# A change to a kernel

A Trainium2 kernel in Tile for eight cores. Each change is traced through the code before it is run; then its result is given, and at the end why.

## The inputs

From the reference program:

~~~python
kernel_name = 'mk_macaron_d1_jaxref_r4_bab598'
_drawn_inputs = setup_float32
def setup_float32(seed: int=0):
    np.random.seed(seed)
    _w = jnp.asarray
    def _L0_attn_setup():
        import jax, jax.numpy as jnp
        import numpy as np
        import math
        HIDDEN = 512
        NUM_HEADS = 16
        HEAD_SIZE = HIDDEN // NUM_HEADS
        BATCH = 2
        SEQ = 512
        key = jax.random.key(0)
        k_x, k_wq, k_bq, k_wo, k_bo = jax.random.split(key, 5)
        scale_in = 1.0 / math.sqrt(HIDDEN)
        return {'x': jax.random.normal(k_x, (BATCH, SEQ, HIDDEN), dtype=jnp.float32), 'Wqkv': jax.random.normal(k_wq, (HIDDEN, 3 * HIDDEN), dtype=jnp.float32) * scale_in, 'bqkv': jax.random.normal(k_bq, (3 * HIDDEN,), dtype=jnp.float32) * 0.01, 'Wo': jax.random.normal(k_wo, (HIDDEN, HIDDEN), dtype=jnp.float32) * scale_in, 'bo': jax.random.normal(k_bo, (HIDDEN,), dtype=jnp.float32) * 0.01}
    _L0_attn_in = _L0_attn_setup()
    def _L0_ffn_setup():
        import jax, jax.numpy as jnp
        import numpy as np
        B, S, D_IN, D_OUT = (4, 512, 512, 512)
        EPS = 1e-10
        key = jax.random.key(0)
        kx, kw, kb = jax.random.split(key, 3)
        x = jax.random.normal(kx, (B, S, D_IN), dtype=jnp.float32)
        weight = jax.random.normal(kw, (D_OUT, D_IN), dtype=jnp.float32) * 0.02
        bias = jax.random.normal(kb, (D_OUT,), dtype=jnp.float32) * 0.02
        return {'x': x, 'weight': weight, 'bias': bias}
    _L0_ffn_in = _L0_ffn_setup()
    _d = {'L0_attn_x': _L0_attn_in['x'], 'L0_attn_Wqkv': _L0_attn_in['Wqkv'], 'L0_attn_bqkv': _L0_attn_in['bqkv'], 'L0_attn_Wo': _L0_attn_in['Wo'], 'L0_attn_bo': _L0_attn_in['bo'], 'L0_ffn_weight': _L0_ffn_in['weight'], 'L0_ffn_bias': _L0_ffn_in['bias']}
    _x0 = _d['L0_attn_x']
    _d['L0_attn_x'] = jax.random.normal(jax.random.fold_in(jax.random.key(0), 1), (4, 1024, 512), dtype=_x0.dtype)
    del _x0
    return _d
def setup_float32(seed=0):
    import zlib
    import numpy as np
    out = dict(_drawn_inputs(seed))
    spreads = {}
    factors = {'L0_attn_bqkv': 5.845, 'L0_attn_bo': 5.996}
    for name, (base, spread) in spreads.items():
        noise = np.random.default_rng([zlib.crc32(name.encode()), seed]).standard_normal(out[name].shape)
        drawn = base * np.exp(spread * noise) if base else spread * noise
        out[name] = jnp.asarray(drawn.astype(out[name].dtype))
    for name, factor in factors.items():
        out[name] = (out[name] * factor).astype(out[name].dtype)
    return out
def setup_inputs():
    return {k: jnp.asarray(v).astype(jnp.bfloat16) for k, v in setup_float32(0).items()}
~~~

## The kernel

This version passes the check below. Lines that stand in the diff are not repeated here, as marked.

~~~python
import math
from concourse import bass, mybir
from concourse.libnrt import (
    PhysicalAddress,
    get_dma_mask_from_physical,
    logical_to_physical_core_id,
)
BF = mybir.dt.bfloat16
F32 = mybir.dt.float32
I32 = mybir.dt.int32
ACTF = mybir.ActivationFunctionType
ALU = mybir.AluOpType
AX = mybir.AxisListType
ENG = mybir.EngineType
D = 512
H = 16
HD = 32
VW = HD + 1
T = 4
LN_EPS = 1e-5
# ... lines 21 to 26 stand in the diff
    pa = PhysicalAddress.from_phys(phys)
    return pa, get_dma_mask_from_physical(arm.pa.phys, phys)
def kernel(tc, ins, outs):
    nc = tc.nc
    x_d = ins["L0_attn_x"]
    wqkv_d = ins["L0_attn_Wqkv"]
    bqkv_d = ins["L0_attn_bqkv"]
    wo_d = ins["L0_attn_Wo"]
    bo_d = ins["L0_attn_bo"]
    wf_d = ins["L0_ffn_weight"]
    bf_d = ins["L0_ffn_bias"]
    out_d = outs[0]
# ... lines 39 to 44 stand in the diff
        warm = cp.tile([128, 1], F32, name="warm")
        nc.vector.memset(warm[:], 0.0)
        ones_bf = cp.tile([128, D], BF, name="ones_bf")
        nc.vector.memset(ones_bf[:], 1.0)
        ones_f = cp.tile([128, 128], F32, name="ones_f")
        nc.vector.memset(ones_f[:], 1.0)
        wf = cp.tile([128, 4, D], BF, name="wf")
        for a in range(2):
            nc.scalar.dma_start(
                out=wf[:, 2 * a:2 * a + 2],
                in_=wf_d.rearrange("(a p) i -> p a i", p=128)[:, 2 * a:2 * a + 2],
            )
        nc.scalar.activation(warm[:], warm[:], ACTF.Exp)
        pid = nc.sync.partition_id()
        xs = cp.tile([128, T, D], BF, name="xs")
        xsrc = x_d.rearrange("(b) (t i g) d -> b g i t d", g=2, i=128)
        xmine = xsrc[bass.ds(pid // 2, 1), bass.ds(pid % 2, 1)].squeeze(0).squeeze(0)
        nc.sync.dma_start(out=xs[:, 0], in_=xmine[:, 0])
        nc.sync.dma_start(out=xs[:, 1:4], in_=xmine[:, 1:4])
        bfr = cp.tile([128, D], BF, name="bfr")
        nc.sync.dma_start(out=bfr[:], in_=bf_d[:].unsqueeze(0).broadcast_to([128, D]))
        wq = cp.tile([128, 4, 3 * D], BF, name="wq")
        wqv = wqkv_d.rearrange("(a p) n -> p a n", p=128)
        nc.sync.dma_start(out=wq[:, :, D:2 * D], in_=wqv[:, :, D:2 * D])
        bq12 = cp.tile([12, 128], BF, name="bq12")
        nc.sync.dma_start(out=bq12[:], in_=bqkv_d.rearrange("(f p) -> f p", p=128))
        for s in (2, 0):
            nc.sync.dma_start(out=wq[:, :, s * D:(s + 1) * D], in_=wqv[:, :, s * D:(s + 1) * D])
        bor = cp.tile([128, D], BF, name="bor")
        wo = cp.tile([128, 4, D], BF, name="wo")
        nc.sync.dma_start(out=wo[:], in_=wo_d.rearrange("(a p) n -> p a n", p=128))
        nc.sync.dma_start(out=bor[:], in_=bo_d[:].unsqueeze(0).broadcast_to([128, D]))
        ident = cp.tile([128, 128], BF, name="ident")
        nc.gpsimd.affine_select(
            out=ident[:], in_=ones_bf[:, 0:128], pattern=[[-1, 128]], compare_op=ALU.is_equal,
            fill=0.0, base=0, channel_multiplier=1,
        )
        masks = cp.tile([128, 2, 2, 64], BF, name="masks")
        for g in range(2):
            for lo, blk, own in ((0, 0, False), (64, 0, True), (0, 1, True), (64, 1, False)):
                nc.gpsimd.affine_select(
                    out=masks[lo:lo + 64, g, blk], in_=ones_bf[lo:lo + 64, 0:64],
                    pattern=[[1, 64]], compare_op=ALU.is_ge, fill=0.0,
                    base=0 if own else g - 1, channel_multiplier=-1,
                )
        ppid = nc.gpsimd.partition_id()
        mask = cp.tile([128, 1, 2, 64], BF, name="mask")
        nc.gpsimd.tensor_copy(out=mask[:], in_=masks[:, bass.ds(ppid % 2, 1)])
        kb = [cp.tile([128, 4, 4, 64], BF, name=f"kb{t}") for t in range(T)]
        vb = [cp.tile([128, 2, H, VW], BF, name=f"vb{t}") for t in range(T)]
        qz = [cp.tile([128, 4, 4, 128], BF, name=f"qz{t}") for t in range(T)]
        ga = [cp.tile([128, 8, D], BF, name=f"ga{t}") for t in range(T)]
        NPT = 4
        pts = [cp.tile([128, 2, 4, 128], BF, name=f"pt{i}") for i in range(NPT)]
        pds = [cp.tile([128, 64 + 1024], BF, name=f"pd{i}") for i in range(NPT)]
        def zero(ap):
            nc.gpsimd.memset(ap.bitcast(F32), 0.0)
        for t in range(T):
            nc.gpsimd.memset(vb[t][0:64, 0, :, HD:VW], 1.0)
            nc.gpsimd.memset(vb[t][64:128, 1, :, HD:VW], 1.0)
# ... lines 105 to 154 stand in the diff
                nc.tensor.matmul(dummy[:], lhsT=ones_bf[:, 0:128], rhs=ones_bf[:], start=True, stop=True)
        keep_warm(6)
        asum = cp.tile([128, 4], F32, name="asum")
        wr = cp.tile([128, 4, 4, 128], BF, name="wr")
        wtT = cp.tile([128, 4, D], BF, name="wtT")
        for a in range(4):
            tp = ps.tile([128, 4, 128], BF, name="tp", tag="mm")
            for i in range(4):
                nc.tensor.transpose(tp[:, i], wf[:, a, i * 128:(i + 1) * 128], ident[:])
            if a != 1:
                nc.vector.tensor_reduce(
                    out=asum[:, a:a + 1], in_=wf[:, a], axis=AX.X, op=ALU.add,
                    apply_absolute_value=True,
                )
            else:
# ... lines 170 to 179 stand in the diff
        inv_n = 1.0 / (D * D)
        nc.vector.tensor_scalar(thr[:, 0:1], scl[:], scalar1=0.5 * inv_n, scalar2=0.5 * W_EPS, op0=ALU.mult, op1=ALU.add)
        nc.vector.tensor_scalar(thr[:, 1:2], scl[:], scalar1=-0.5 * inv_n, scalar2=-0.5 * W_EPS, op0=ALU.mult, op1=ALU.add)
# ... lines 183 to 208 stand in the diff
            sems=3 * T,
        ) as cc:
            ksem, vsem, gsem = cc.sems[0:T], cc.sems[T:2 * T], cc.sems[2 * T:3 * T]
            def to_peer(sem, moves):
                inc = 0
                for arm in tc.SwitchCoreId([ENG.Pool]):
                    pa, mask_ = _target(arm, arm.logical % 8 ^ 1)
                    inc = mask_.bit_count() * len(moves)
                    for dst, src in moves:
                        cc.remote_dma(
                            dst, src, remote_sem=sem, pid=pa.pnc, routing_id=pa.rid,
                            dma_engine_mask=mask_,
# ... lines 221 to 392 stand in the diff
                    if arm.logical % 8 == 0:
                        nc.sync.dma_start(out=dst[:, 0, 0], in_=ob[:])
                        nc.sync.dma_start(out=dst[:, 0, 1], in_=ga[c][:, 1])
# ... lines 396 to 451 stand in the diff
~~~

## The check

Each version is built for the chip and then run in the instruction-level simulator with its race detector on. The run must end, and the outputs must be finite and agree with the reference within bounds. A version can fail by a data race, a semaphore race, a deadlock, NaN or inf, wrong values, a read of memory that it has not written, or a refusal by the build. The simulator fills memory that was never written with NaN and refuses most reads of bytes that still belong to an earlier tile. Tile gives a tile its slot at its first write; tiles of one tag take their slots in the order in which the code first writes them, while other ready work may be reordered; a deadlock over slots is found when the kernel is built.

## Change 1, to the kernel above

~~~diff
--- before.py
+++ after.py
@@ -21,6 +21,62 @@
 W_EPS = 1e-10
 def input_shard_spec():
     return {}
+class _Order:
+    def __init__(self, **slots):
+        self.free = {}
+        self.tasks = []
+        self.events = {}
+        self.slots = {k: [0.0] * n for k, n in slots.items()}
+    def add(self, prio, gen):
+        self.tasks.append([prio, len(self.tasks), gen, None, False])
+    def set(self, name, t):
+        self.events[name] = t
+    def release(self, name, t):
+        self.slots[name].append(t)
+    def _ask(self, task, value):
+        try:
+            task[3] = task[2].send(value)
+        except StopIteration:
+            task[4] = True
+    def run(self):
+        while True:
+            best = None
+            for task in list(self.tasks):
+                if task[4]:
+                    continue
+                if task[3] is None:
+                    self._ask(task, None)
+                while not task[4]:
+                    what = task[3][0]
+                    if what == "wait" and task[3][1] in self.events:
+                        self._ask(task, self.events[task[3][1]])
+                    else:
+                        break
+                if task[4] or task[3][0] == "wait":
+                    continue
+                if task[3][0] == "slot":
+                    have = self.slots[task[3][1]]
+                    if not have:
+                        continue
+                    key = (max(min(have), task[3][2]), task[0], task[1])
+                else:
+                    eng, cost, ready = task[3]
+                    key = (max(ready, self.free.get(eng, 0.0)), task[0], task[1])
+                if best is None or key < best[0]:
+                    best = key, task
+            if best is None:
+                break
+            key, task = best
+            if task[3][0] == "slot":
+                have = self.slots[task[3][1]]
+                have.remove(min(have))
+                self._ask(task, key[0])
+            else:
+                eng, cost, _ = task[3]
+                end = key[0] + cost
+                self.free[eng] = end
+                self._ask(task, end)
+        assert all(t[4] for t in self.tasks), [(t[0], t[3]) for t in self.tasks if not t[4]]
 def _target(arm, rank):
     base = arm.logical - arm.logical % 8
     phys = logical_to_physical_core_id(base + rank, arm.node_id_4, trn_type="TRN2")
@@ -39,6 +95,7 @@
     with (
         tc.sbuf_pool(name="const", bufs=1) as cp,
         tc.sbuf_pool(name="work", bufs=2) as wp,
+        tc.sbuf_pool(name="stat", bufs=4) as sp,
         tc.psum_pool(name="ps", bufs=2) as ps,
         tc.manual_schedule(engines={ENG.PE, ENG.Activation, ENG.DVE, ENG.Pool}),
     ):
@@ -105,50 +162,70 @@
         zero(qz[0][:].rearrange("p f r q -> p (f r q)"))
         for i in range(NPT):
             zero(pds[i][:, 0:512])
+        order = _Order(mm=2, sc=2, pv=1, pt=NPT, pd=NPT)
+        PE, ACT, DVE, POOL = "pe", "act", "dve", "pool"
+        HOP = 150
         act_copy, dve_copy = nc.scalar.copy, nc.vector.tensor_copy
-        def rsqrt(eng, var, tag):
-            v = wp.tile([128, 1], F32, name="rv" + tag)
-            w = wp.tile([128, 1], F32, name="rw" + tag)
-            y = [wp.tile([128, 1], F32, name=f"ry{i}" + tag) for i in range(3)]
-            u = [wp.tile([128, 1], F32, name=f"ru{i}" + tag) for i in range(2)]
+        def rsqrt(which, t, var, tag):
+            eng = nc.vector if which == DVE else nc.gpsimd
+            cost = [70, 70, 70, 190, 130, 190, 130] if which == DVE else [150] * 7
+            v = sp.tile([128, 1], F32, name="rv" + tag)
+            w = sp.tile([128, 1], F32, name="rw" + tag)
+            y = [sp.tile([128, 1], F32, name=f"ry{i}" + tag) for i in range(3)]
+            u = [sp.tile([128, 1], F32, name=f"ru{i}" + tag) for i in range(2)]
+            t = yield which, cost[0], t
             eng.tensor_scalar(v[:], var, scalar1=LN_EPS, scalar2=None, op0=ALU.add)
+            yield which, cost[1], t
             eng.tensor_scalar(w[:], var, scalar1=LN_EPS, scalar2=-0.5, op0=ALU.add, op1=ALU.mult)
-            yield
+            t = yield which, cost[2], t + 125
             eng.tensor_scalar(
                 y[0][:].bitcast(I32), v[:].bitcast(I32), scalar1=-0.5, scalar2=float(0x5F376908),
                 op0=ALU.mult, op1=ALU.add,
             )
-            yield
             for i, c in enumerate((1.5008789, 1.5000006)):
+                t = yield which, cost[3 + 2 * i], t + 125
                 eng.tensor_scalar(u[i][:], y[i][:], scalar1=y[i][:], scalar2=w[:], op0=ALU.mult, op1=ALU.mult)
-                yield
+                t = yield which, cost[4 + 2 * i], t + 125
                 eng.tensor_scalar(y[i + 1][:], u[i][:], scalar1=c, scalar2=y[i][:], op0=ALU.add, op1=ALU.mult)
-                yield
-            return y[2]
-        def normed(eng, src, tag):
-            st = wp.tile([128, 6], F32, name="st" + tag)
-            mv = wp.tile([128, 2], F32, name="mv" + tag)
+            return y[2], t
+        def normed(which, t, src, tag):
+            st = sp.tile([128, 6], F32, name="st" + tag)
+            mv = sp.tile([128, 2], F32, name="mv" + tag)
+            t = yield DVE, 602, t
             nc.vector.bn_stats(st[:], src)
-            yield
+            t = yield DVE, 75, t + 125
             nc.vector.bn_aggr(mv[:], st[:])
-            yield
-            rs = yield from rsqrt(eng, mv[:, 1:2], tag)
-            z = wp.tile([128, D], BF, name="z" + tag)
+            rs, t = yield from rsqrt(which, t + HOP, mv[:, 1:2], tag)
+            z = (sp if tag in "ab" else wp).tile([128, D], BF, name="z" + tag)
+            t = yield DVE, 400, t + HOP
             nc.vector.tensor_scalar(z[:], src, scalar1=mv[:, 0:1], scalar2=rs[:], op0=ALU.subtract, op1=ALU.mult)
-            yield
-            return z
-        def transposed(z, tag, copy):
+            return z, t
+        def transposed(t, z, tag, split=False):
+            s = yield "slot", "mm", t + HOP
+            t = yield PE, 260, s
             tp = ps.tile([128, 4, 128], BF, name="tpz" + tag, tag="mm")
             for i in range(4):
                 nc.tensor.transpose(tp[:, i], z[:, i * 128:(i + 1) * 128], ident[:])
-            zt = wp.tile([128, 4, 128], BF, name="zt" + tag)
-            copy(zt[:], tp[:])
-            return zt
-        def ffn(zt):
-            y = ps.tile([128, D], F32, name="y", tag="mm")
+            zt = (sp if tag in "ab" else wp).tile([128, 4, 128], BF, name="zt" + tag)
+            if split:
+                t1 = yield ACT, 265, t + HOP
+                act_copy(zt[:, 0:2], tp[:, 0:2])
+                t2 = yield DVE, 320, t + HOP
+                dve_copy(zt[:, 2:4], tp[:, 2:4])
+                t = max(t1, t2)
+            else:
+                t = yield ACT, 478, t + HOP
+                act_copy(zt[:], tp[:])
+            order.release("mm", t + HOP)
+            return zt, t
+        def product(t, lhsT, rhs, shape, name):
+            s = yield "slot", "mm", t + HOP
+            t = yield PE, 980, s
+            y = ps.tile(shape, F32, name=name, tag="mm")
+            flat = y[:] if len(shape) == 2 else y[:].rearrange("p h d -> p (h d)")
             for i in range(4):
-                nc.tensor.matmul(y[:], lhsT=zt[:, i], rhs=wtT[:, i], start=i == 0, stop=i == 3)
-            return y
+                nc.tensor.matmul(flat, lhsT=lhsT[:, i], rhs=rhs[:, i], start=i == 0, stop=i == 3)
+            return y, t
         dummy = ps.tile([128, D], F32, name="dummy", tag="sc")
         def keep_warm(n):
             for _ in range(n):
@@ -170,10 +247,11 @@
                 junk = wp.tile([128, D], BF, name="junk")
                 nc.scalar.activation(junk[:], wf[:, a], ACTF.Abs, accum_out=asum[:, a:a + 1])
             nc.scalar.copy(wr[:, :, a, :], tp[:])
-            keep_warm(2)
+            keep_warm(1)
+        keep_warm(2)
         tot_ps = ps.tile([128, 4], F32, name="mm")
         nc.tensor.matmul(tot_ps[:], lhsT=ones_f[:], rhs=asum[:], start=True, stop=True)
-        keep_warm(14)
+        keep_warm(16)
         scl = cp.tile([128, 1], F32, name="scl")
         nc.vector.tensor_reduce(out=scl[:], in_=tot_ps[:], axis=AX.X, op=ALU.add)
         thr = cp.tile([128, 3], F32, name="thr")
@@ -183,26 +261,35 @@
         nc.vector.tensor_scalar(thr[:, 2:3], scl[:], scalar1=0.5 * inv_n, scalar2=None, op0=ALU.mult)
         half = thr[:, 2:3]
         def ternary():
+            t = 0
             for i in range(4):
                 up = wp.tile([128, D], BF, name="up")
                 dn = wp.tile([128, D], BF, name="dn")
                 src = wr[:, i].rearrange("p a b -> p (a b)")
+                yield DVE, 263, t
                 nc.vector.tensor_scalar(up[:], src, scalar1=thr[:, 0:1], scalar2=None, op0=ALU.is_gt)
-                yield
+                t = yield DVE, 263, t
                 nc.vector.tensor_scalar(dn[:], src, scalar1=thr[:, 1:2], scalar2=None, op0=ALU.is_lt)
-                yield
+                t = yield DVE, 335, t + 125
                 nc.vector.tensor_tensor(wtT[:, i], up[:], dn[:], op=ALU.subtract)
-                yield
+                t -= 335
+            order.set("wt", t + 335 + HOP)
         hbf = cp.tile([128, D], F32, name="hbf")
         nc.gpsimd.tensor_scalar(hbf[:], bfr[:], scalar1=0.5, scalar2=None, op0=ALU.mult)
         xb = [cp.tile([128, D], F32, name=f"xb{t}") for t in range(T)]
-        for t in range(2):
-            nc.gpsimd.tensor_tensor(xb[t][:], xs[:, t], hbf[:], op=ALU.add)
         x1 = [cp.tile([128, D], F32, name=f"x1{t}") for t in range(T)]
         x1b = [cp.tile([128, D], F32, name=f"x1b{t}") for t in range(T)]
         bo2 = cp.tile([128, D], F32, name="bo2")
         bvb = cp.tile([128, 4, 128], BF, name="bvb")
         bq = cp.tile([128, 12], F32, name="bq")
+        def pool_early():
+            for t in range(T):
+                f = yield POOL, 1107, 0
+                nc.gpsimd.tensor_tensor(xb[t][:], xs[:, t], hbf[:], op=ALU.add)
+                order.set(f"xb{t}", f + HOP)
+            for t in range(1, T):
+                yield POOL, 1150, 0
+                zero(qz[t][:].rearrange("p f r q -> p (f r q)"))
         with tc.collective(
             replica_groups=[list(range(8))],
             shared_outs=[*(k[:] for k in kb), *(v[:] for v in vb), *(g[:] for g in ga)],
@@ -221,172 +308,232 @@
                         )
                 return inc
             def qkv_bias():
+                s = yield "slot", "mm", 3000
+                t = yield PE, 60, s
                 bp = ps.tile([128, 12], BF, name="bqp", tag="mm")
                 nc.tensor.transpose(bp[:], bq12[:], ident[0:12, 0:12])
+                t = yield DVE, 80, t + HOP
                 nc.vector.tensor_copy(bq[:], bp[:])
-            def out_bias():
+                order.release("mm", t + HOP)
+                order.set("bq", t)
+                t = yield POOL, 550, 9000
                 nc.gpsimd.tensor_copy(out=bvb[:], in_=bq[:, 8:12].unsqueeze(2).broadcast_to([128, 4, 128]))
-                bp = ps.tile([128, D], F32, name="bp", tag="mm")
-                for i in range(4):
-                    nc.tensor.matmul(bp[:], lhsT=bvb[:, i], rhs=wo[:, i], start=i == 0, stop=i == 3)
+                bp, t = yield from product(t, bvb, wo, [128, D], "bp")
+                t = yield DVE, 602, t + HOP
                 nc.vector.tensor_tensor(bo2[:], bp[:], bor[:], op=ALU.add)
-            def head(t):
-                early = t < 2
-                eng = nc.vector if early else nc.gpsimd
-                z = yield from normed(eng, xs[:, t], "a")
-                zt = transposed(z, "a", act_copy)
-                yield
-                y = ffn(zt)
-                nc.vector.scalar_tensor_tensor(x1[t][:], y[:], half, xb[t][:], op0=ALU.mult, op1=ALU.add)
-                yield
-                z = yield from normed(eng, x1[t][:], "b")
-                yield
-                zt = transposed(z, "b", act_copy)
-                yield
+                order.release("mm", t + HOP)
+                order.set("bo", t + HOP)
+            def head(i):
+                early = i < 2
+                z, t = yield from normed(DVE if early else POOL, 0, xs[:, i], "a")
+                zt, t = yield from transposed(t, z, "a")
+                w = yield "wait", "wt"
+                b = yield "wait", f"xb{i}"
+                y, t = yield from product(max(t, w), zt, wtT, [128, D], "y")
+                t = yield DVE, 663, max(b, t + HOP)
+                nc.vector.scalar_tensor_tensor(x1[i][:], y[:], half, xb[i][:], op0=ALU.mult, op1=ALU.add)
+                order.release("mm", t + HOP)
+                order.set(f"x1{i}", t + HOP)
+                z, t = yield from normed(DVE if early else POOL, t + 125, x1[i][:], "b")
+                zt, tz = yield from transposed(t, z, "b")
+                t = yield "slot", "mm", tz + HOP
                 kp = ps.tile([128, 4, 2, 64], F32, name="kp", tag="mm")
                 for f in range(4):
-                    for i in range(4):
+                    t = yield PE, 260, t
+                    for j in range(4):
                         nc.tensor.matmul(
                             kp[:, f].rearrange("p u c -> p (u c)"),
-                            lhsT=wq[:, i, D + f * 128:D + (f + 1) * 128], rhs=zt[:, i],
-                            start=i == 0, stop=i == 3,
+                            lhsT=wq[:, j, D + f * 128:D + (f + 1) * 128], rhs=zt[:, j],
+                            start=j == 0, stop=j == 3,
                         )
-                    yield
-                act_copy(kb[t][:, :, 0:4:3], kp[:])
-                kinc = to_peer(ksem[t], [(kb[t][:, f, p], kb[t][:, f, q]) for f in range(4) for p, q in ((1, 0), (2, 3))])
-                yield
-                vp = ps.tile([128, H, HD], F32, name="vp", tag="mm")
-                for i in range(4):
-                    nc.tensor.matmul(
-                        vp[:].rearrange("p h d -> p (h d)"), lhsT=zt[:, i], rhs=wq[:, i, 2 * D:3 * D],
-                        start=i == 0, stop=i == 3,
-                    )
-                yield
-                act_copy(vb[t][0:64, 0, :, 0:HD], vp[0:64])
-                dve_copy(vb[t][64:128, 1, :, 0:HD], vp[64:128])
-                vinc = to_peer(
-                    vsem[t],
-                    [(vb[t][64:128, 0], vb[t][0:64, 0]), (vb[t][0:64, 1], vb[t][64:128, 1])],
-                )
-                yield
-                if t == 0:
-                    qkv_bias()
+                t = yield ACT, 478, t + HOP
+                act_copy(kb[i][:, :, 0:4:3], kp[:])
+                order.release("mm", t + HOP)
+                order.add(0, exchange_k(i, t + HOP))
+                t = yield "slot", "mm", tz + HOP
                 qp = ps.tile([128, 4, 128], F32, name="qp", tag="mm")
                 for f in range(4):
-                    for i in range(4):
+                    t = yield PE, 260, t
+                    for j in range(4):
                         nc.tensor.matmul(
-                            qp[:, f], lhsT=wq[:, i, f * 128:(f + 1) * 128], rhs=zt[:, i],
-                            start=i == 0, stop=i == 3,
+                            qp[:, f], lhsT=wq[:, j, f * 128:(f + 1) * 128], rhs=zt[:, j],
+                            start=j == 0, stop=j == 3,
                         )
-                    yield
+                order.add(0, queries(i, qp, t + HOP))
+                vp, t = yield from product(tz, zt, wq[:, :, 2 * D:3 * D], [128, H, HD], "vp")
+                t1 = yield ACT, 478, t + HOP
+                act_copy(vb[i][0:64, 0, :, 0:HD], vp[0:64])
+                t2 = yield DVE, 598, t + HOP
+                dve_copy(vb[i][64:128, 1, :, 0:HD], vp[64:128])
+                t = max(t1, t2)
+                order.release("mm", t + HOP)
+                order.add(0, exchange_v(i, t + HOP))
+                yield "wait", "bo"
+                yield POOL, 1217, t
+                nc.gpsimd.tensor_tensor(x1b[i][:], x1[i][:], bo2[:], op=ALU.add)
+                order.set(f"x1b{i}", t + HOP)
+            def queries(i, qp, t):
+                b = yield "wait", "bq"
                 qb = wp.tile([128, 4, 128], BF, name="qb")
+                t = yield DVE, 602, max(t, b)
                 nc.vector.tensor_tensor(
                     qb[:], qp[:], bq[:, 0:4].unsqueeze(2).broadcast_to([128, 4, 128]), op=ALU.add,
                 )
-                yield
+                order.release("mm", t + HOP)
+                t += HOP
                 for r in range(4):
-                    eng.tensor_copy(out=qz[t][32 * r:32 * r + 32, :, r], in_=qb[32 * r:32 * r + 32])
-                    yield
-                cc.wait_inc(ksem[t], kinc, acquire=[kb[t][:, :, 1:3]])
-                cc.wait_inc(vsem[t], vinc, acquire=[vb[t][64:128, 0], vb[t][0:64, 1]])
-                if t == 0:
-                    out_bias()
-                if t + 2 < T:
-                    nc.gpsimd.tensor_tensor(xb[t + 2][:], xs[:, t + 2], hbf[:], op=ALU.add)
-                nc.gpsimd.tensor_tensor(x1b[t][:], x1[t][:], bo2[:], op=ALU.add)
-                if t + 1 < T:
-                    zero(qz[t + 1][:].rearrange("p f r q -> p (f r q)"))
-            pvs = {}
+                    if i < 2:
+                        f = yield DVE, 202, t
+                        nc.vector.tensor_copy(out=qz[i][32 * r:32 * r + 32, :, r], in_=qb[32 * r:32 * r + 32])
+                    else:
+                        f = yield POOL, 550, t
+                        nc.gpsimd.tensor_copy(out=qz[i][32 * r:32 * r + 32, :, r], in_=qb[32 * r:32 * r + 32])
+                order.set(f"q{i}", f + HOP)
+            def exchange_k(i, t):
+                t = yield POOL, 900, t
+                inc = to_peer(ksem[i], [(kb[i][:, f, p], kb[i][:, f, q]) for f in range(4) for p, q in ((1, 0), (2, 3))])
+                t = yield POOL, 100, t + 1800
+                cc.wait_inc(ksem[i], inc, acquire=[kb[i][:, :, 1:3]])
+                order.set(f"k{i}", t + HOP)
+            def exchange_v(i, t):
+                t = yield POOL, 700, t
+                inc = to_peer(
+                    vsem[i],
+                    [(vb[i][64:128, 0], vb[i][0:64, 0]), (vb[i][0:64, 1], vb[i][64:128, 1])],
+                )
+                t = yield POOL, 100, t + 1800
+                cc.wait_inc(vsem[i], inc, acquire=[vb[i][64:128, 0], vb[i][0:64, 1]])
+                order.set(f"v{i}", t + HOP)
+            steps = [(c, tt, f) for c in range(T) for tt in range(c + 1) for f in range(4)]
+            parts = [None] * len(steps)
             count = [0, 0]
-            def scores(step):
-                c, tt, f = step
-                dg = tt == c
-                sc = ps.tile([128, 2, 4, 128], F32, name="sc")
-                k = count[dg]
-                count[dg] += 1
-                lhs = [kb[tt][:, f, 2 * u:2 * u + 2, :].rearrange("p a b -> p (a b)") for u in range(2)]
-                if dg:
-                    half_sc = sc[:, 0, 0:2].rearrange("p a (b q) -> p (a b) q", b=2)
-                    nc.tensor.matmul(half_sc, lhsT=lhs[1], rhs=qz[c][:, f, :, 64:128], start=True, stop=True)
-                    nc.tensor.matmul(sc[:, 1], lhsT=lhs[0], rhs=qz[c][:, f], start=True, stop=True)
-                    pt = pds[k % NPT]
-                    v = pt[:, 64:1088].rearrange("p (b r q) -> p b r q", b=2, r=4)
-                    nc.scalar.activation(v[:, 0, :, 0:64], half_sc, ACTF.Exp, scale=1.0 / math.sqrt(HD))
-                    nc.scalar.activation(v[:, 1], sc[:, 1], ACTF.Exp, scale=1.0 / math.sqrt(HD))
-                else:
-                    for u in range(2):
-                        nc.tensor.matmul(sc[:, u], lhsT=lhs[u], rhs=qz[c][:, f], start=True, stop=True)
-                    pt = pts[k % NPT]
-                    nc.scalar.activation(pt[:], sc[:], ACTF.Exp, scale=1.0 / math.sqrt(HD))
-                return pt
-            def causal(step, pt):
-                if step[0] == step[1]:
-                    v = pt[:, 64:1088].rearrange("p (b r q) -> p b r q", b=2, r=4)[:, :, :, 0:64]
-                    nc.vector.tensor_tensor(
-                        v, v, mask[:, 0].unsqueeze(2).broadcast_to([128, 2, 4, 64]), op=ALU.mult,
-                    )
-            def values(step, pt, first):
-                c, tt, f = step
-                if first:
-                    pvs[c] = [ps.tile([128, 8, VW], F32, name=f"pv{b}", bufs=1) for b in range(2)], [True, True]
-                pv, fresh = pvs[c]
-                bank = f // 2
-                for r in range(4):
-                    h = 4 * f + r
-                    for u in range(2):
-                        if tt == c:
-                            o = 576 + 128 * r if u == 0 else 128 * r
-                            lhs = pt[:, o:o + 128]
-                        else:
-                            lhs = pt[:, u, r]
-                        nc.tensor.matmul(
-                            pv[bank][:, h % 8, :], lhsT=lhs, rhs=vb[tt][:, u, h, :],
-                            start=fresh[bank], stop=tt == c and u == 1, skip_group_check=True,
+            def scores():
+                for k, (c, tt, f) in enumerate(steps):
+                    t = yield "wait", f"q{c}"
+                    t = max(t, (yield "wait", f"k{tt}"))
+                    dg = tt == c
+                    t = yield "slot", "sc", t
+                    t = yield PE, 400 if dg else 500, t
+                    sc = ps.tile([128, 2, 4, 128], F32, name="sc")
+                    lhs = [kb[tt][:, f, 2 * u:2 * u + 2, :].rearrange("p a b -> p (a b)") for u in range(2)]
+                    if dg:
+                        half_sc = sc[:, 0, 0:2].rearrange("p a (b q) -> p (a b) q", b=2)
+                        nc.tensor.matmul(half_sc, lhsT=lhs[1], rhs=qz[c][:, f, :, 64:128], start=True, stop=True)
+                        nc.tensor.matmul(sc[:, 1], lhsT=lhs[0], rhs=qz[c][:, f], start=True, stop=True)
+                    else:
+                        for u in range(2):
+                            nc.tensor.matmul(sc[:, u], lhsT=lhs[u], rhs=qz[c][:, f], start=True, stop=True)
+                    parts[k] = sc
+                    order.set(f"sc{k}", t + HOP)
+            def exps():
+                for k, (c, tt, f) in enumerate(steps):
+                    t = yield "wait", f"sc{k}"
+                    sc = parts[k]
+                    dg = tt == c
+                    t = yield "slot", "pd" if dg else "pt", t
+                    n = count[dg]
+                    count[dg] += 1
+                    t = yield ACT, 742 if dg else 904, t
+                    if dg:
+                        half_sc = sc[:, 0, 0:2].rearrange("p a (b q) -> p (a b) q", b=2)
+                        pt = pds[n % NPT]
+                        v = pt[:, 64:1088].rearrange("p (b r q) -> p b r q", b=2, r=4)
+                        nc.scalar.activation(v[:, 0, :, 0:64], half_sc, ACTF.Exp, scale=1.0 / math.sqrt(HD))
+                        nc.scalar.activation(v[:, 1], sc[:, 1], ACTF.Exp, scale=1.0 / math.sqrt(HD))
+                    else:
+                        pt = pts[n % NPT]
+                        nc.scalar.activation(pt[:], sc[:], ACTF.Exp, scale=1.0 / math.sqrt(HD))
+                    parts[k] = pt
+                    order.release("sc", t + HOP)
+                    order.set(f"exp{k}", t + HOP)
+            def masks_on():
+                for k, (c, tt, f) in enumerate(steps):
+                    t = yield "wait", f"exp{k}"
+                    if tt == c:
+                        t = yield DVE, 340, t
+                        v = parts[k][:, 64:1088].rearrange("p (b r q) -> p b r q", b=2, r=4)[:, :, :, 0:64]
+                        nc.vector.tensor_tensor(
+                            v, v, mask[:, 0].unsqueeze(2).broadcast_to([128, 2, 4, 64]), op=ALU.mult,
                         )
-                        fresh[bank] = False
-            def tail(c):
+                        t += HOP
+                    order.set(f"p{k}", t)
+            def values():
+                for k, (c, tt, f) in enumerate(steps):
+                    t = yield "wait", f"p{k}"
+                    t = max(t, (yield "wait", f"v{tt}"))
+                    if tt == 0 and f == 0:
+                        t = max(t, (yield "slot", "pv", t))
+                        pv, fresh = [ps.tile([128, 8, VW], F32, name=f"pv{b}", bufs=1) for b in range(2)], [True, True]
+                    t = yield PE, 225, t
+                    pt, bank = parts[k], f // 2
+                    for r in range(4):
+                        h = 4 * f + r
+                        for u in range(2):
+                            if tt == c:
+                                o = 576 + 128 * r if u == 0 else 128 * r
+                                lhs = pt[:, o:o + 128]
+                            else:
+                                lhs = pt[:, u, r]
+                            nc.tensor.matmul(
+                                pv[bank][:, h % 8, :], lhsT=lhs, rhs=vb[tt][:, u, h, :],
+                                start=fresh[bank], stop=tt == c and u == 1, skip_group_check=True,
+                            )
+                            fresh[bank] = False
+                    order.release("pd" if tt == c else "pt", t + HOP)
+                    if tt == c and f == 3:
+                        order.add(6 + c, tail(c, pv, t + HOP))
+            def tail(c, pv, t):
                 last = c == T - 1
-                eng = nc.vector if last else nc.gpsimd
-                pv = pvs[c][0]
                 rd = wp.tile([128, 2, 8], F32, name="rd")
                 at = wp.tile([128, H, HD], BF, name="at")
+                t = yield DVE, 230, t
                 for b in range(2):
                     nc.vector.reciprocal(rd[:, b], pv[b][:, :, HD])
+                t = yield DVE, 670, t + 100
                 for b in range(2):
                     nc.vector.tensor_tensor(
                         at[:, 8 * b:8 * b + 8], pv[b][:, :, 0:HD],
                         rd[:, b].unsqueeze(2).broadcast_to([128, 8, HD]), op=ALU.mult,
                     )
-                yield
-                yield
-                att = transposed(at[:].rearrange("p h d -> p (h d)"), "o", act_copy)
-                yield
-                op = ps.tile([128, D], F32, name="op", tag="mm")
-                for i in range(4):
-                    nc.tensor.matmul(op[:], lhsT=att[:, i], rhs=wo[:, i], start=i == 0, stop=i == 3)
+                order.release("pv", t + HOP)
+                att, t = yield from transposed(t, at[:].rearrange("p h d -> p (h d)"), "o", last)
+                b = yield "wait", f"x1b{c}"
+                op, t = yield from product(t, att, wo, [128, D], "op")
                 x2 = wp.tile([128, D], F32, name="x2")
+                t = yield DVE, 602, max(b, t + HOP)
                 nc.vector.tensor_tensor(x2[:], op[:], x1b[c][:], op=ALU.add)
-                yield
-                z = yield from normed(eng, x2[:], "c")
-                x2b = wp.tile([128, D], F32, name="x2b")
-                nc.gpsimd.tensor_tensor(x2b[:], x2[:], hbf[:], op=ALU.add)
-                yield
-                zt = transposed(z, "c", act_copy)
-                yield
-                y = ffn(zt)
-                yield
+                order.release("mm", t + HOP)
+                order.add(7, bias2(c, x2, t + HOP))
+                z, t = yield from normed(DVE if last else POOL, t + 125, x2[:], "c")
+                zt, t = yield from transposed(t, z, "c", last)
+                x2b = yield "wait", f"x2b{c}"
+                y, t = yield from product(t, zt, wtT, [128, D], "y")
                 ob = cp.tile([128, D], BF, name=f"ob{c}")
-                nc.vector.scalar_tensor_tensor(ob[:], y[:], half, x2b[:], op0=ALU.mult, op1=ALU.add)
+                t = yield DVE, 663, t + HOP
+                nc.vector.scalar_tensor_tensor(ob[:], y[:], half, x2bs[c][:], op0=ALU.mult, op1=ALU.add)
+                order.release("mm", t + HOP)
+                order.add(0, gather(c, ob, t + HOP))
+            x2bs = {}
+            def bias2(c, x2, t):
+                t = yield POOL, 1217, t
+                x2bs[c] = wp.tile([128, D], F32, name="x2b")
+                nc.gpsimd.tensor_tensor(x2bs[c][:], x2[:], hbf[:], op=ALU.add)
+                order.set(f"x2b{c}", t + HOP)
+            def gather(c, ob, t):
+                t = yield POOL, 500, t
+                total = 0
                 for arm in tc.SwitchCoreId([ENG.Pool]):
                     me = arm.logical % 8
+                    total = sum(_target(arm, r)[1].bit_count() for r in range(1, 8))
                     if me:
                         pa, m = _target(arm, 0)
                         cc.remote_dma(
                             ga[c][:, me], ob[:], remote_sem=gsem[c], pid=pa.pnc, routing_id=pa.rid,
                             dma_engine_mask=m,
                         )
-                    else:
-                        total = sum(_target(arm, r)[1].bit_count() for r in range(1, 8))
+                yield POOL, 300, t + 3000
+                for arm in tc.SwitchCoreId([ENG.Pool]):
+                    if arm.logical % 8 == 0:
                         cc.wait_inc(gsem[c], total, acquire=[ga[c][:]])
                 dst = out_d.rearrange("b (t i g) d -> t i b g d", g=2, i=128)[c]
                 for arm in tc.SwitchCoreId([ENG.SP]):
@@ -396,56 +543,13 @@
                         nc.sync.dma_start(
                             out=dst[:, 1:4], in_=ga[c][:, 2:8].rearrange("p (b g) d -> p b g d", g=2),
                         )
-            def advance(g, n):
-                for _ in range(n):
-                    if next(g, g) is g:
-                        return True
-                return False
-            steps = [(c, tt, f) for c in range(T) for tt in range(c + 1) for f in range(4)]
-            heads = [head(t) for t in range(T)]
-            tern = ternary()
-            n0 = 0
-            while not advance(heads[0], 1):
-                n0 += 1
-                advance(tern, 2 if n0 > 1 else 0)
-                if n0 == 9:
-                    for _ in tern:
-                        pass
-                if n0 > 12:
-                    advance(heads[1], 1)
-            LAG = 2
-            side, pts_of = [heads[1]], {}
-            rate = {}
-            def emit_values(k):
-                step = steps[k]
-                c = step[0]
-                values(step, pts_of.pop(k), k == 0 or steps[k - 1][0] != c)
-                if k == len(steps) - 1 or steps[k + 1][0] != c:
-                    side.append(tail(c))
-                    advance(side[-1], 1)
-            for k, step in enumerate(steps):
-                c = step[0]
-                if k == 0 or steps[k - 1][0] != c:
-                    if c:
-                        while not advance(heads[c], 1):
-                            pass
-                    if c == 0:
-                        side.append(heads[2])
-                    if c == 2:
-                        side.append(heads[3])
-                pts_of[k] = scores(step)
-                if k >= LAG:
-                    causal(steps[k - LAG], pts_of[k - LAG])
-                for g in list(side):
-                    if advance(g, 8 if g is heads[1] else 3 if g in heads else 2):
-                        side.remove(g)
-                if k >= LAG:
-                    emit_values(k - LAG)
-            for k in range(len(steps) - LAG, len(steps)):
-                causal(steps[k], pts_of[k])
-            for k in range(len(steps) - LAG, len(steps)):
-                emit_values(k)
-            while side:
-                for g in list(side):
-                    if advance(g, 1):
-                        side.remove(g)
+            order.add(1, ternary())
+            order.add(0, scores())
+            order.add(0, exps())
+            order.add(0, masks_on())
+            order.add(1, values())
+            for t in range(T):
+                order.add(2 + t, head(t))
+            order.add(8, qkv_bias())
+            order.add(9, pool_early())
+            order.run()
~~~

### Trace

1. The hunks in order.
- A host-side class `_Order` with tasks, events and slots `mm`, `sc`, `pv`, `pt`, `pd`.
- A new SBUF pool `stat` with 4 buffers.
- `rsqrt`, `normed`, `transposed` and `product` become costed generators. `transposed` gains `split`, where ACT and DVE each copy half of one PSUM tile.
- `keep_warm` counts change.
- `ternary` sets `wt`. `pool_early` makes `xb` and clears `qz[1..3]`.
- Heads, queries, the K and V exchanges, scores, exps, masks, values and tails become separate tasks.
- The gather is split into two Pool switches, with `total` computed in every arm.
- The hand-written interleave is replaced by `order.run()`.

2. Does `_Order` emit producers before consumers? `_ask` sends the end time, and the generator emits its instruction before the next yield. A `set` or `release` stands after that emission: `parts[k] = sc`, then `order.set(f"sc{k}", ...)`; `cc.wait_inc(ksem[i], ...)`, then `order.set(f"k{i}", ...)`. Modelled times affect only the order of choice. Every event wait therefore points to an instruction already emitted, so the per-engine streams fit one global order.

3. Can the host run end with unfinished tasks? Holders of `mm` go on without another wait, except `queries`, which waits on `bq` while holding `qp`. `qkv_bias` asks for a slot at 3000. On DVE, ternary, the `bn_stats` of heads 0 and 1 and their first short steps fill the early time: ternary takes 0-526, head 0 `bn_stats` 526-1128, subtract 1128-1463, and so on, with the last subtract near 5000. Head 0's first transpose comes after 6000. The `bqp` slot is taken first, and `bq` is set before any `qp`. `y` waits on `xb`, `op` on `x1b` and the final `y` on `x2b`, each before asking for a slot. The assertion holds.

4. PSUM slots. Each release follows the last read: `kp` after `act_copy`, `vp` after both copies, `qp` after the `qb` add, `sc` after the Exps, `pv` after both multiplies. Banks: `mm` 2 x 1, `sc` 4 KiB each so 2 x 2, `pv0` and `pv1` one each, making 8. `dummy` is last written in `keep_warm(16)`, before any score. A new first write always follows the emitted last read of one earlier tile, so a free slot exists.

5. Probability buffers. `exps` takes `pt` or `pd` before writing `pts[n % NPT]`. Off-diagonal n = 0..3 uses the first four. n = 4 needs one release, and `values` releases in step order, so it is n = 0's, the same buffer. The last off-diagonal, n = 23, reuses buffer 3 after n = 19. Diagonals number 16 and follow the same rule. No exponent overwrites a part still to be read.

6. `qz` has no event for its clearing. Could `zero(qz[1])` be emitted after the copies of `queries(1)`, wiping them? `pool_early` has priority 9 but ready time 0, so it takes Pool whenever nothing better is ready. Its work is 4 x 1107 + 3 x 1150 = 7878. The competing early Pool work is the rsqrt of heads 2 and 3, about 2100, and `bvb` at 9000. The last clear starts near 9000 or before. For the other side, head 0: first rsqrt ends near 6650, `z` near 7250, `y` near 9400, `x1` near 10200, second normalisation past 13000, `kp` past 15000, `qp` past 16000. Head 1 is no earlier in kind. The clears come first with several thousand to spare, and the tracked write-write dependency orders them on the chip. `qz[0]` is cleared before the run.

7. Rotating SBUF tiles. `stat` holds four of each tag, one per head. `qb` has two buffers for four queries. The third add needs the DVE copies of query 0 or 1, which have priority 0 and are ready directly after their add. Tail tiles in `wp` also have two: tail 0 starts after step 3, tail 2 after step 23, twenty steps of roughly 900 on ACT, longer than a tail of about 10000. Tail 0 is emitted out before tail 2 needs a third buffer.

8. Space: constants come to about 154112 bytes per partition. `work` has about 12352 x 2 = 24704. `stat` has 4 x 4096 = 16384, plus 27 small tags x 4 x 32 = 3456. The sum is about 198656, against about 208 KiB. It fits by some 14 KiB.

9. The split copy: `act_copy(zt[:, 0:2], tp[:, 0:2])` and `dve_copy(zt[:, 2:4], tp[:, 2:4])` read one bank in the same quadrants. The Trainium skill's PSUM page says that two such reads at once raise a collision. Both reads are of the one tile `tp`, and Tile serialises a same-bank pair of two engines within a tensor. That costs time only. A bf16 PSUM read is legal for both.

10. Accumulation. The four `f` groups of `kp` or `qp` can be parted by other PE work, but each group completes before the next `start` in its bank, and other tiles hold other banks. The skill's PSUM page says `first_mm` clears bits and not data, so finished groups survive. For `pv`, only the first matmul of each bank starts, through `fresh[bank]`.

11. Exchanges. `exchange_k(i)` is added after the K copy and `exchange_v(i)` after both V copies. Each sends and then waits on its own `ksem[i]` or `vsem[i]`. The order is the same on all cores, so a peer's send stands before the corresponding wait on its Pool, and Pool cannot block in a ring. Scores wait on `k{tt}`, values on `v{tt}`.

12. The gather. Formerly `total` was computed and used in the arm of core 0. Now `total = sum(_target(arm, r)[1].bit_count() for r in range(1, 8))` runs in every arm, and the second switch uses the last arm's value. If the last arm is core 7, that sum contains a core-to-itself mask (7,7) and lacks (7,0). Too large a total would hang core 0; too small would let `ga` be read early. The body of `get_dma_mask_from_physical` is not printed. `to_peer` similarly uses the last arm's `inc` for all arms, though only for neighbours. If the mask size is equal for all pairs on a chip, the total is unchanged. The printed lines show no inequality, so this stays open.

13. The split of send and wait: all Pool streams have the send of gather c before core 0's wait, and core 0's SP DMA of `ga[c]` is traced after the acquiring wait. `ob{c}` has its own constant buffer. The order is sound.

14. Weighing: emission order, slots, clears and space close. The riskiest new access is the read of `ga[c]` under the last arm's `total`; `cc.wait_inc(gsem[c], total, acquire=[ga[c][:]])` closes it provided mask sizes are uniform. If they are not, a hang is the likeliest result. The forecast is a pass, with that reservation.

Verdict before the run: it passes the check (chance of passing: 73 in 100).

### Result

The version deadlocked.

~~~text
concourse.bass_interp.DeadlockException: Deadlock detected!
 Core 0 deadlocked waiting for Sem109 (collective_8_88), sem=80 is_ge 88 in instruction I-63638
 Core 0 deadlocked waiting for Sem96 (barrier_Pool_Activation_PE_DVE_SP_gather), sem=3 is_ge 4 in instruction I-44603
~~~

## Trying a fix

Step 12 names the fault: `total` of the last arm reaches core 0's `cc.wait_inc(gsem[c], total, ...)`. The message gives the inequality: Sem109 stands at 80, and 88 is awaited. The barrier's 3 of 4 likely follows. `total` must be summed inside core 0's own arm.

~~~diff
--- before.py
+++ after.py
@@ -522,8 +522,6 @@
             def gather(c, ob, t):
                 t = yield POOL, 500, t
-                total = 0
                 for arm in tc.SwitchCoreId([ENG.Pool]):
                     me = arm.logical % 8
-                    total = sum(_target(arm, r)[1].bit_count() for r in range(1, 8))
                     if me:
                         pa, m = _target(arm, 0)
@@ -535,4 +533,5 @@
                 for arm in tc.SwitchCoreId([ENG.Pool]):
                     if arm.logical % 8 == 0:
+                        total = sum(_target(arm, r)[1].bit_count() for r in range(1, 8))
                         cc.wait_inc(gsem[c], total, acquire=[ga[c][:]])
                 dst = out_d.rearrange("b (t i g) d -> t i b g d", g=2, i=128)[c]
~~~

Core 0 again announces the sum from its own masks, as in the version that passed, so the count can be met. `to_peer` still uses the last arm's `inc`, but it did so in the passing version, and its neighbour pairs were satisfied there. The patch adds no tile and no semaphore. What remains is a fault that the deadlock hid in the later gathers or in the output values, which step 6 argues only by modelled times. Chance of passing: 88 in 100.

The patched version passed the check.

The run confirms that core 0's own sum can be met and that nothing hidden behind the deadlock fails the check; the patched version was not run on a chip. The patch cures the fault and gives up nothing of the change: send and wait stay in separate switches. `to_peer` still carries the last arm's `inc` out of its loop; summing it per arm would be the safer form, though this run needed no mending there.

## Why change 1 failed

A declared count must equal the increments of that receiver's senders, so it has to be worked out for the core that declares it, unless that sum is the same for every core. This comes from the code and the run: `_target` takes its mask from `arm.pa.phys` and the target. Before the change, the core-0 `else` held both the sum and the `cc.wait_inc`. After it, core 0 declared the last arm's sum, 88, while its senders brought 80. A chip would hang too; the Trainium skill's hang page names unsatisfiable semaphore waits as a usual cause.

The trace in hindsight. Step 12 found the place, the leaked name and the hang, then left it open on "If the mask size is equal for all pairs on a chip, the total is unchanged". Step 14 turned that untested condition into a pass. The printed code gave reason to doubt it: the mask is a function of both physical ids, and the sum runs over `r` instead of multiplying one size by seven. A non-zero last arm sums over a different set of pairs, its pair with itself among them.

Steps 11 and 13 treat `cc.wait_inc` as a wait on Pool. By default it executes nothing and only declares a count, so "Pool cannot block in a ring" holds for another reason: no Pool wait stands there. In step 13 the order of send and wait was sound, but the count was not.

The last arm's `inc` in `to_peer`, also raised in step 12, remains in the patched version, which passed.

To carry over. When a change moves a semaphore count out of the core arm that uses it, work out which arm's value the name holds at `wait_inc`, and compare it with the sum of that receiver's senders. Do not assume that DMA masks have one size for every pair of cores.
